# A change to a kernel

A Trainium2 kernel in raw Bass. Each change is traced through the code before it is run; then its result is given, and at the end why.

## The inputs

From the reference program:

~~~python
kernel_name = 'mk_early_fusion_d1_tok_img768_r4_15b259'
~~~

The reference program's inputs, by name, type and shape:

~~~text
x: float32 [32, 224, 224, 3]
txt: float32 [32, 77, 192]
L0_tok_W: float32 [192, 768]
L0_tok_b: float32 [192]
L0_tok_cls_token: float32 [1, 1, 192]
L0_tok_pos_embed: float32 [1, 197, 192]
L0_attn_Wq: float32 [192, 192]
L0_attn_bq: float32 [192]
L0_attn_Wk: float32 [192, 192]
L0_attn_bk: float32 [192]
L0_attn_Wv: float32 [192, 192]
L0_attn_bv: float32 [192]
L0_attn_Wo: float32 [192, 192]
L0_attn_bo: float32 [192]
L0_ffn_Wsc: float32 [192, 4]
L0_ffn_bsc: float32 [4]
L0_ffn_W1c: float32 [4, 192, 768]
L0_ffn_b1c: float32 [4, 768]
L0_ffn_W2c: float32 [4, 768, 192]
L0_ffn_b2c: float32 [4, 192]
L0_ffn_Wsu: float32 [192, 4]
L0_ffn_bsu: float32 [4]
L0_ffn_W1u: float32 [4, 192, 768]
L0_ffn_b1u: float32 [4, 768]
L0_ffn_W2u: float32 [4, 768, 192]
L0_ffn_b2u: float32 [4, 192]
~~~

## The kernel

This version passes the check below. Parts that the changes do not touch are left out, as marked.

~~~python
from contextlib import ExitStack
import numpy as np
import concourse.bass as bass
# ... lines 4 to 9 stand in the diff
AX = mybir.AxisListType
P = 128
B = 32
D = 192
NPATCH, NTXT = 196, 77
S = 1 + NPATCH + NTXT
HEADS, HD = 12, 16
GROUPS, GH = 3, 4
TT = 3
TOFF = [0, 128, 256]
TLEN = [128, 128, S - 256]
IMG1 = 1 + NPATCH - 128
KC = 96
EC = 6
EPS = 1e-5
BIG = -1e30
PARTS = 6
KS_ROWS = PARTS * HD
KROWS = KS_ROWS + 3
SCALE = 0.25
Q2 = S - 32
NE = 8
FREE = 1
LOOPED = B - 4
FF = 768
NX = 4
N = B * S
CAP = N // NX
COLS = B * TT
ROWS = 256
CT = (N + NX * (ROWS - 1)) // ROWS
UT = (N - CAP + NX * (ROWS - 1)) // ROWS
DEPTH = 4
TILES = -(-(CT + UT) // DEPTH) * DEPTH
FC = FF // P
W1O, W2O, B1O, B2O = 0, 2 * FF, 2 * FF + FC * D, 2 * FF + FC * D + FC
WCOLS = B2O + D
RU, RC = D + 2, 2 * D + 2
NOWHERE = 2.0 ** 14
KTH = max(CT, UT) + 2
# ... lines 50 to 59 left out
class Batch:
    def __init__(self, half, par):
        self.half, self.par, self.n = half, par, half * 2 + par
    def next(self):
        return Batch(self.half + self.par, 1 - self.par)
class Turn:
# ... lines 66 to 72 left out
    def in_max_banks(self, u=None):
        return self.mids * (HEADS // 2) + self.pres * 2 + (0 if u is None else (HEADS // 2 if self.mid else 0) + u // 4)
# ... lines 75 to 78 left out
    def before(self, use=None):
        k = self.uses.index(use) // 2 if use else 0
        return self.ats * (len(AT) // 2) + self.mids * (len(MID) // 2) + self.pres * (len(PRE) // 2) + self.news * (len(NEW) // 2) + k
def rounds(eng, body):
# ... lines 83 to 86 left out
    with eng.Fori(0, B // 2 - 2) as half:
        for par in range(2):
            at = Batch(half, par)
            body(Turn(at, at.next(), at.next().next(), at.next().next().next()))
# ... lines 91 to 94 left out
        self.eng, self.sem, self.at, self.mid, self.pre = eng, sem, at, mid, pre
# ... lines 96 to 107 left out
def attention(nc, A, logits, h2_d, xn2_d, xc_d, xu_d):
    ctx = ExitStack()
    with ctx:
        def sb(name, shape, dt=F32):
            return ctx.enter_context(nc.sbuf_tensor(name, shape, dt))
        def ps(name, shape, dt=F32):
            return ctx.enter_context(nc.psum_tensor(name, shape, dt))
        def sem(name):
            return ctx.enter_context(nc.semaphore(name))
# ... lines 117 to 126 left out
        w_qkv = sb("w_qkv", [KC + 1, 2, 3 * D])
        w_o = sb("w_o", [KC + 1, 2, D])
        w_r = sb("w_r", [KC + 1, 2, NE])
# ... lines 130 to 137 left out
        xnT = sb("xnT", [KC + 1, 2, S])
# ... lines 139 to 145 left out
        V = [sb(f"V{i}", [P, TT, HEADS, 32]) for i in range(2)]
# ... lines 147 to 156 left out
        attT = sb("attT", [KC + 1, 2, S])
        h2 = [sb(f"hh{i}", [P, TT, D]) for i in range(2)]
        xn2 = [sb(f"xn2{i}", [P, TT, D]) for i in range(2)]
        xn2T = sb("xn2T", [KC + 1, 2, S])
        padding = sb("padding", [P, ROWS // P, RC])
        SP_ = [ps(f"scores{i}", [P, 512]) for i in range(3)]
        MP = [ps(f"maxs{i}", [P, 512]) for i in range(2)]
        UP = ps("attn", [P, 512])
        G = [ps(f"gen{i}", [P, 512]) for i in range(2)]
# ... lines 166 to 198 left out
        apart = {e: sem(f"apart_{i}") for i, e in enumerate((nc.sync.engine, nc.gpsimd.engine, nc.vector.engine, nc.tensor.engine))}
# ... lines 200 to 208 left out
        def _(sp):
# ... lines 210 to 218 left out
            def body(t):
                if not t.pre and not t.at:
                    for b in (t.new, t.new.next()):
# ... lines 222 to 224 left out
                if t.new and not (isinstance(t.new.n, int) and t.new.n == B - 1):
                    for e in g_emptied:
                        wait_apart(sp, e, t.before())
                    load_x(t.new.next())
# ... lines 229 to 256 left out
        def _(pe):
# ... lines 258 to 266 left out
            def embed(t, k):
# ... lines 268 to 272 left out
                for c in range(EC):
                    mm = pe.matmul(G[g][0:m, 0:D], xT[b.par][:, c, cols], w_emb[:, c, :], start=(c == 0), stop=(c == EC - 1))
                mm.then_inc(g_filled[g], 1)
# ... lines 276 to 287 left out
            def maxs2(t, j):
# ... lines 289 to 291 left out
                for i in range(GH):
                    head, rows = GH * j + i, slice(32 * i, 32 * i + 32)
                    pe.matmul(G[g][rows, 0:S], q[r, head, Q2:S], k[r, head, :], start=True, stop=False, skip_group_check=True)
                    mm = pe.matmul(G[g][rows, Q2:S], identb[0:32, 0:32], mask_qk[0:32, 0:32], start=False, stop=True,
                                   tile_position=(0, 32 * i), skip_group_check=True)
                mm.then_inc(g_filled[g], 1)
            def turn_tokens(t, src, use):
                c = int(use[-1])
                g = fill(t, use)
                for k in range(TT):
                    mm = pe.transpose(G[g][0:KC, TOFF[k]:TOFF[k] + TLEN[k]], src[0:TLEN[k], k, c * KC:(c + 1) * KC],
                                      ident[0:TLEN[k], 0:TLEN[k]])
                mm.then_inc(g_filled[g], 1)
            def turn_max(t):
# ... lines 306 to 308 left out
                for k in range(TT):
                    mm = pe.transpose(Gb[g][0:3 * HEADS, k * P:(k + 1) * P], nmp[:, k].rearrange("p h r -> p (h r)"), identb[:])
                mm.then_inc(g_filled[g], 1)
            def project_in(t, *uses):
                for use in uses:
# ... lines 314 to 318 left out
                    pe.matmul(o, xnT[0:KC, 1, tok], w_qkv[0:KC, 1, cols], start=False, stop=True).then_inc(g_filled[g], 1)
            def turn_parts(t, u):
# ... lines 321 to 329 left out
                for i in range(3):
                    for k in range(TT):
                        mm = pe.transpose(bank[0:KS_ROWS, i * S + TOFF[k]:i * S + TOFF[k] + TLEN[k]],
                                          stk[0:TLEN[k], k, 3 * u + i, :, :].rearrange("p a d -> p (a d)"),
                                          identb[0:TLEN[k], 0:TLEN[k]])
                mm.then_inc(filled, 1)
# ... lines 336 to 354 left out
            def values(t, j):
# ... lines 356 to 359 left out
                for k, (lo, n, at) in enumerate(((0, S, 0), (P, 146, S), (2 * P, TLEN[2], 420))):
                    for i in range(GH):
                        rows = TLEN[k]
                        mm = pe.matmul(UP[32 * i:32 * i + 32, lo:S], V[b.par][0:rows, k, GH * j + i, :],
                                       pt[0:rows, i, at:at + n], start=(k == 0), stop=(k == 2),
                                       tile_position=(0, 32 * i), skip_group_check=True)
                mm.then_inc(u_filled, 1)
            def turn_values(t, k):
                if k == 0:
                    pe.wait_ge(u_read, t.at.n * GROUPS + GROUPS + FREE)
                for j in range(GROUPS):
                    mm = pe.transpose(SP_[k][0:TLEN[k], j * P:(j + 1) * P], Usb[:, j, TOFF[k]:TOFF[k] + TLEN[k]], ident[:])
                mm.then_inc(ut_filled, 1)
            def project(t):
                have(t, ("at0", "at1"), "o0")
                for use, tiles in (("o0", (0, 1)), ("o1", (2,))):
                    g = fill(t, use)
                    for k in tiles:
# ... lines 378 to 380 left out
                        mm = pe.matmul(o, attT[0:KC, 1, tok], w_o[0:KC, 1, :], start=False, stop=True)
                    mm.then_inc(g_filled[g], 1)
            def route(t):
# ... lines 384 to 386 left out
                pe.matmul(SP_[0][0:NE, 0:S], w_r[0:KC, 1, :], xn2T[0:KC, 1, :], start=False, stop=True).then_inc(r_filled, 1)
# ... lines 388 to 437 left out
        def copy_parts(eng, t, u, bank):
            dst = (QS if u < 4 else KS)[t.pre.par][0:KS_ROWS, 3 * (u % 4):3 * (u % 4) + 3, :]
            src = bank[0:KS_ROWS, 0:3 * S].rearrange("p (h s) -> p h s", s=S)
            if eng is nc.scalar:
                return eng.activation(dst, src, ACT.Copy)
            return eng.tensor_copy(dst, src)
        @block.scalar
        def _(act):
# ... lines 446 to 451 left out
            def copy_tokens(t, use, dst):
                g, c = take(t, use), int(use[-1])
                act.activation(dst[0:KC, c, :], G[g][0:KC, 0:S], ACT.Copy).then_inc(g_emptied[g], 1)
            def pairs(t, k):
# ... lines 456 to 459 left out
                act.activation(stk[0:n, k, 0:HEADS, 0:3, :], q.broadcast_to([n, HEADS, 3, HD]), ACT.Copy)
                act.activation(stk[0:n, k, HEADS:2 * HEADS, 0:4:3, :], kk.broadcast_to([n, HEADS, 2, HD]), ACT.Copy)
                act.activation(stk[0:n, k, HEADS:2 * HEADS, 5:6, :], kk, ACT.Copy).then_inc(part0, 1)
            def pairs1(t, k):
# ... lines 464 to 467 left out
                act.activation(stk[0:n, k, 0:HEADS, 3:5, :], q.broadcast_to([n, HEADS, 2, HD]), ACT.Copy)
                act.activation(stk[0:n, k, HEADS:2 * HEADS, 1:5:3, :], kk.broadcast_to([n, HEADS, 2, HD]), ACT.Copy).then_inc(part1, 1)
# ... lines 470 to 478 left out
            def attended(t, j):
                act.wait_ge(u_filled, t.at.n * GROUPS + j + 1)
                act.activation(Usb[:, j, :], UP[:, 0:S], ACT.Copy).then_inc(u_read, 1)
            def values_out(t, k):
                g = take(t, f"v{k}")
                act.activation(V[t.pre.par][0:TLEN[k], k, :, 0:HD],
                               G[g][0:TLEN[k], 0:D].rearrange("p (h d) -> p h d", d=HD), ACT.Copy).then_inc(g_emptied[g], 1)
            def body(t):
# ... lines 487 to 499 left out
                if t.mid:
                    g = take(t, "mT")
                    act.activation(mT[:], Gb[g][0:3 * HEADS, 0:TT * P].rearrange("p (t q) -> p t q", q=P), ACT.Copy).then_inc(g_emptied[g], 1)
# ... lines 503 to 519 left out
        def _(pool):
# ... lines 521 to 524 left out
            def pad(rows, width, tile):
                dst = rows[bass.ds(tile * ROWS, ROWS), :].rearrange("(p t) d -> p t d", p=P)
# ... lines 527 to 558 left out
        def _(dve):
# ... lines 560 to 564 left out
            for x in (xnT, attT, xn2T):
                dve.memset(x[KC:KC + 1, :, :], 1.0).then_inc(consts_set, 1)
# ... lines 567 to 579 left out
            def norm(src, dst, which, ready, b):
# ... lines 581 to 590 left out
                def scale():
                    dve.wait_ge(rstd_ready[which], b.n + 1)
                    for i in range(TT):
                        n = TLEN[i]
                        ins = dve.tensor_scalar(dst[0:n, i, :], src[0:n, i, :], mv[0:n, which, i, 0:1],
                                                rstd[0:n, which, i:i + 1], ALU.subtract, ALU.mult)
# ... lines 597 to 608 left out
            def max_parts(t):
# ... lines 610 to 616 left out
                a2 = st.done(dve.tensor_tensor(nmd[:], nm[:], p0, ALU.subtract))
# ... lines 618 to 620 left out
                dve.tensor_tensor(p2, nmd[:], p1, ALU.subtract).then_inc(nmax_ready, 1)
# ... lines 622 to 629 left out
            def second(t, k):
                n = TLEN[k]
                dve.wait_ge(part0, t.pre.n * TT + k + 1)
                dve.tensor_tensor(d1[0:n, k, :].rearrange("p (h d) -> p h d", d=HD),
                                  rr[0:n, k, :].rearrange("p (h d) -> p h d", d=HD), stk[0:n, k, :, 0, :],
                                  ALU.subtract).then_inc(diff1, 1)
            def third(t, k):
# ... lines 637 to 639 left out
                dve.tensor_tensor(stk[0:n, k, 0:HEADS, 5, :], dd[:, 0:HEADS], stk[0:n, k, 0:HEADS, 3, :], ALU.subtract)
                dve.tensor_tensor(stk[0:n, k, HEADS:2 * HEADS, 2, :], dd[:, HEADS:2 * HEADS],
                                  stk[0:n, k, HEADS:2 * HEADS, 1, :], ALU.subtract).then_inc(parts_ready, 1)
# ... lines 643 to 695 left out
                    stats()
                    aggr()
                if pre:
                    rotate(t, 2)
                if b:
                    scale()
                if pre:
                    second(t, 0)
                    second(t, 1)
                if t.new:
                    embedded(t, 0)
                if pre:
                    second(t, 2)
                    third(t, 0)
                    third(t, 1)
                if t.new:
                    embedded(t, 1)
                if pre:
                    third(t, 2)
                if b:
                    dve.wait_ge(r_filled, b.n + 1)
                    dve.tensor_copy(logits[:, b.n, :], SP_[0][0:NE, 0:S]).then_inc(r_read, 1)
                if pre:
                    for u in (1, 3, 5, 7):
                        i = u // 2 % 2
                        dve.wait_ge(m_filled[i], t.in_max_banks(u) + 1)
                        copy_parts(dve, t, u, Mb[i]).then_inc(m_read[i], 1)
                st.end()
            rounds(dve, body)
class Tile:
    def __init__(self, quad, i, search=False, settle=False, spread=False, unique=False):
        self.opens = i == 0 and (unique or isinstance(quad, int) and quad == 0)
        self.closes = i == DEPTH - 1 and (unique or isinstance(quad, int) and quad == SWITCH)
        self.quad, self.i, self.n = quad, i, quad * DEPTH + i
        self.par = i % 2
        self.search, self.settle, self.spread = search, settle, spread
        self.unique = self.n >= CT if isinstance(quad, int) else unique
        self.number = self.n if isinstance(quad, int) else None
    def before(self, k):
        quad, i = (self.quad, self.i - k) if self.i >= k else (self.quad - 1, self.i - k + DEPTH)
# ... lines 736 to 741 stand in the diff
SPREAD_END = SPREAD + B // 2 // DEPTH
LAST_QUAD = TILES // DEPTH - 1
assert SPREAD_END <= SWITCH
assert 2 * DEPTH * SEARCH >= 27
def tiles(eng, body, load_end):
    def straight(quad, **kind):
        for i in range(DEPTH):
            body(Tile(quad, i, **kind))
    def loop(a, b, **kind):
        with eng.Fori(a, b) as quad:
            for i in range(DEPTH):
                body(Tile(quad, i, **kind))
    straight(0, search=True)
    loop(1, SEARCH, search=True)
    straight(SETTLE, settle=True)
    straight(SPREAD, spread=True)
    loop(SPREAD + 1, SPREAD_END, spread=True)
    for quad in range(SPREAD_END, SWITCH + 1):
        straight(quad)
    end = load_end(eng)
    with eng.Fori(SWITCH + 1, LAST_QUAD + 1) as quad:
        with eng.If(quad * DEPTH < end):
            for i in range(DEPTH):
                body(Tile(quad, i, unique=True))
        with eng.Else():
            eng.nop()
def experts(nc, A, logits, h2_d, xn2_d, xc_d, xu_d, out):
    ctx = ExitStack()
    with ctx:
        def sb(name, shape, dt=F32):
            return ctx.enter_context(nc.sbuf_tensor(name, shape, dt))
        def ps(name):
            return ctx.enter_context(nc.psum_tensor(name, [P, 512], F32))
        def sem(name):
            return ctx.enter_context(nc.semaphore(name))
        def sems(name, n=DEPTH):
            return [sem(f"{name}{i}") for i in range(n)]
        consts = sb("route_consts", [P, CWIDTH])
        C, at = {}, 0
        for name, n in CONSTS.items():
            C[name] = consts[:, at:at + n]
            at += n
        by_token = sb("by_token", [P, COLS, NE])
        before = sb("before", [P, P])
        ones = sb("ones", [P, P])
        eye = sb("eye", [P, P])
        z = sb("z", [P, COLS, 2, NX])
        ez = sb("ez", [P, COLS, 2, NX])
        mx = sb("mx", [P, COLS, 2])
        total = sb("total", [P, COLS, 2])
        pmax = sb("pmax", [P, COLS, 2])
        OH = sb("OH", [P, 2, NX, COLS])
        key = sb("key", [P, NX, COLS])
        T = sb("T", [P, NX])
        cand = sb("cand", [P, NX])
        step = sb("step", [P, 1])
        gain = sb("gain", [P, NX])
        part = sb("part", [P, NX])
        need = sb("need", [P, NX])
        flag = sb("flag", [P, NX, COLS])
        tie = sb("tie", [P, NX, COLS])
        run_ = sb("run", [P, NX, COLS])
        rk = sb("rk", [P, NX, COLS])
        posf = sb("posf", [P, COLS])
        drop = sb("drop", [P, COLS])
        more = sb("more", [P, NX, KTH])
        nt = sb("nt", [P, NX])
        first = sb("first", [P, NX])
        first_row = sb("first_row", [P, NX])
        tcmp = sb("tcmp", [P, TILES, NX - 1])
        tex = sb("tex", [P, TILES])
        pos = sb("pos", [P, 2, COLS], U32)
        meta = sb("meta", [P, 2, COLS, 2])
        wrow = sb("wrow", [P, TILES], U32)
        end_tile = sb("end_tile", [1, 1], U32)
        end_stored = sb("end_stored", [1, 1], U32)
        end_f = sb("end_f", [1, 1])
        quads_f = sb("quads_f", [1, TILES // DEPTH])
        tok = sb("tok", [P, 4, TT, RC])
        idx = sb("idx", [P, 4, TT], U32)
        widx = [sb(f"widx{i}", [P, 1], U32) for i in range(DEPTH)]
# ... lines 823 to 829 stand in the diff
        Y = [sb(f"Y{i}", [P, ROWS // P, D]) for i in range(DEPTH)]
        xt_ps, y_ps, cnt_ps, in_col, of_col = (ps(f"{x}_ps") for x in ("xt", "y", "cnt", "in_col", "of_col"))
        h_ps = [ps(f"h_ps{i}") for i in range(3)]
        r_in = sem("r_in")
        z_ready, e_ready = sem("z_ready"), sem("e_ready")
        turned_in = sem("turned_in")
        v = sem("v_steps")
        part_ready, counted = sem("part_ready"), sem("counted")
        ranks_in, ranks_out = sem("ranks_in"), sem("ranks_out")
        placed = sem("placed")
        tok_in = sems("tok_in")
        idx_ready = sem("idx_ready")
        tok_out = sems("tok_out")
        apart = {e: sem(f"apart_x{i}") for i, e in enumerate((nc.sync.engine, nc.gpsimd.engine, nc.vector.engine))}
        def wait_apart(eng, semaphore, value):
            eng.wait_ge(semaphore, value)
            eng.sem_inc(apart[eng.engine], 1)
        made = 0
        def done(ins):
            nonlocal made
            made += 1
            ins.then_inc(v, 1)
            nc.vector.wait_ge(v, made)
        dve = nc.vector
        bc = lambda x, shape: x.broadcast_to(shape)
        by_e = lambda x: bc(x.rearrange("p (e a) -> p e a", a=1), [P, NX, COLS])
        by_c = lambda x: bc(x.rearrange("p (a c) -> p a c", a=1), [P, NX, COLS])
        over_e = lambda x: x.rearrange("p e c -> p c e")
        flat = lambda x: x.rearrange("p e c -> p (e c)")
        def column_ranks(k):
            n = NX * COLS
            def scan():
                dve.wait_ge(ranks_out, k + 1)
                done(dve.tensor_tensor_scan(flat(run_[:]), C["seg"], of_col[:, 0:n], 0.0, ALU.mult, ALU.add))
            return [scan,
                    lambda: done(dve.tensor_tensor(flat(rk[:]), flat(run_[:]), of_col[:, 0:n], ALU.subtract)),
                    lambda: done(dve.tensor_tensor(flat(rk[:]), flat(rk[:]), in_col[:, 0:n], ALU.add))]
        def place(kind, tile0, last_tile):
            cnt = run_[:, :, COLS - 1]
            n = last_tile - tile0
# ... lines 870 to 872 left out
            steps_ = [
# ... lines 874 to 877 left out
                lambda: done(dve.tensor_tensor(first[:], first[:], nt[:], ALU.subtract)),
                lambda: done(dve.tensor_scalar(first_row[:], first[:], float(-row0), float(ROWS), ALU.add, ALU.mult)),
# ... lines 880 to 887 left out
            if kind == 1:
                quads = C["tile"][0:1, 0:TILES:DEPTH]
                steps_ += [
# ... lines 891 to 894 left out
                    lambda: done(dve.tensor_scalar(end_stored[:], end_f[:], float(SWITCH + 1), 32.0, ALU.max, ALU.mult))]
            return steps_
        with nc.Block() as block:
            @block.sync
            def _(sp):
# ... lines 900 to 902 left out
                def load(buf, n, quad):
                    if not isinstance(quad, int):
                        wait_apart(sp, tok_out[buf], quad * (16 * TT))
# ... lines 906 to 910 left out
                with sp.Fori(1, B // 4) as quad:
                    for i in range(4):
                        load(i, quad * 4 + i, quad)
            @block.gpsimd
            def _(pool):
                pool.wait_ge(placed, 1)
                def send(buf, n, quad):
                    if not isinstance(quad, int):
                        wait_apart(pool, tok_out[buf], quad * (16 * TT))
# ... lines 920 to 922 left out
                    wait_apart(pool, tok_in[buf], quad * 64 + 64)
                    for k in range(TT):
                        r = slice(0, TLEN[k])
                        pool.indirect_dma_start(xc_d[:, :], bass.IndirectOffsetOnAxis(idx[r, buf, k:k + 1], 0), tok[r, buf, k, :],
                                                None, bounds_check=CT * ROWS - 1, oob_is_err=False).then_inc(tok_out[buf], 16)
                for i in range(4):
                    send(i, i, 0)
                with pool.Fori(1, B // 4) as quad:
                    for i in range(4):
                        send(i, quad * 4 + i, quad)
# ... lines 933 to 939 left out
            def _(pe):
                pe.wait_ge(r_in, 48)
                for b in range(B):
                    bank = (in_col, of_col)[b // (B // 2)]
                    for k in range(TT):
                        at = (b % (B // 2) * TT + k) * NE
                        mm = pe.transpose(bank[0:TLEN[k], at:at + NE], logits[:, b, TOFF[k]:TOFF[k] + TLEN[k]], eye[0:NE, 0:NE])
                mm.then_inc(turned_in, 1)
# ... lines 948 to 951 left out
            def _(dve):
                last = lambda x: bc(x.rearrange("p c (s a) -> p c s a", a=1), [P, COLS, 2, NX])
                order = bc(C["rank"].rearrange("p (a b e) -> p a b e", a=1, b=1), [P, COLS, 2, NX])
                for x, value in ((ones, 1.0), (T, 0.0), (step, 1.0)):
                    done(dve.memset(x[:], value))
                for x in base:
                    done(dve.memset(x[:], 0.0))
                dve.wait_ge(r_in, 48)
                done(dve.memset(by_token[:], 0.0))
                dve.wait_ge(turned_in, 1)
                for half, bank in enumerate((in_col, of_col)):
                    n = COLS // 2
                    src = bank[:, 0:n * NE].rearrange("p (b t e) -> p b t e", t=TT, e=NE)
                    dst = by_token[:, half * n:(half + 1) * n, :].rearrange("p (b t) e -> p b t e", t=TT)
                    dve.tensor_copy(dst[:, :, 0:2, :], src[:, :, 0:2, :])
                    ins = dve.tensor_copy(dst[0:TLEN[2], :, 2, :], src[0:TLEN[2], :, 2, :])
                done(ins)
                lg = by_token[:].rearrange("p c (s e) -> p c s e", s=2)
                done(dve.tensor_reduce(mx[:], lg, AX.X, ALU.max))
                dve.tensor_tensor(z[:], lg, last(mx), ALU.subtract).then_inc(z_ready, 1)
                dve.wait_ge(e_ready, 1)
                done(dve.tensor_reduce(total[:], ez[:], AX.X, ALU.add))
                done(dve.reciprocal(mx[:], total[:]))
                done(dve.tensor_tensor(ez[:], ez[:], last(mx), ALU.mult))
                done(dve.tensor_reduce(pmax[:], ez[:], AX.X, ALU.max))
                done(dve.tensor_tensor(z[:], ez[:], last(pmax), ALU.is_equal))
                done(dve.tensor_tensor(z[:], z[:], order, ALU.mult))
                done(dve.tensor_reduce(total[:], z[:], AX.X, ALU.max))
                done(dve.tensor_tensor(OH[:].rearrange("p s e c -> p c s e"), last(total), order, ALU.is_equal))
                done(dve.tensor_tensor(OH[:, 0], OH[:, 0], by_c(C["valid"]), ALU.mult))
                dve.sem_inc(ranks_in, 1)
                done(dve.tensor_tensor(OH[:, 1], OH[:, 1], by_c(C["valid"]), ALU.mult))
                done(dve.tensor_tensor(key[:], OH[:, 0], by_c(pmax[:, :, 0]), ALU.mult))
                done(dve.reciprocal(mx[:], pmax[:]))
                done(dve.tensor_tensor(meta[:, :, :, 0].rearrange("p s c -> p c s"), pmax[:], mx[:], ALU.mult))
                for kind in range(2):
                    done(dve.tensor_copy(meta[:, kind, :, 1], C["ids"]))
                for f in column_ranks(0) + place(0, 0, CT):
                    f()
                done(dve.tensor_copy(pos[:, 0, :], posf[:]))
                dve.sem_inc(placed, 1)
        w_in = sems("w_in")
        rows_in = sems("rows_in")
# ... lines 995 to 1001 stand in the diff
        spread_in = sems("spread_in")
        spread_out = sems("spread_out")
        spread_ready = sem("spread_ready")
        block = ctx.enter_context(nc.Block())
        def spread_images(t):
            for u in range(2):
                k = 2 * t.i + u
                yield (t.quad - SPREAD) * (2 * DEPTH) + k, k % 4, (t.quad - SPREAD) * 2 + k // 4
        out_rows = out.rearrange("b s d -> (b s) d")
        unique_rows = (TILES - CT) * ROWS
        def load_end(eng):
            if eng is not nc.vector:
                eng.wait_ge(placed, 2)
            return eng.value_load(end_tile[0:1, 0:1], min_val=0, max_val=TILES)
        @block.sync
        def _(sp):
            def body(t):
                if t.spread:
                    for n, buf, use in spread_images(t):
                        if not (isinstance(use, int) and use == 0):
                            wait_apart(sp, spread_out[buf], use * (16 * TT))
                        sp.dma_start(tok[:, buf, 0:2, 0:D], xn2_d[n, 0:2 * P, :].rearrange("(t p) d -> p t d", p=P)).then_inc(spread_in[buf], 16)
                        sp.dma_start(tok[0:TLEN[2], buf, 2, 0:D], xn2_d[n, 2 * P:S, :]).then_inc(spread_in[buf], 16)
                if t.at_least(DEPTH):
                    wait_apart(sp, y_ready, t.n - (DEPTH - 1))
                if t.unique:
                    if t.number == CT:
                        for e in spread_out:
                            sp.wait_ge(e, B // 4 * 16 * TT)
                    sp.dma_start(X[t.i][:, :, 0:RU], xu_d[bass.ds((t.n - CT) * ROWS, ROWS), :].rearrange("(t p) d -> p t d", p=P)
                                 ).then_inc(rows_in[t.i], 16)
                else:
                    sp.dma_start(X[t.i][:], xc_d[bass.ds(t.n * ROWS, ROWS), :].rearrange("(t p) d -> p t d", p=P)).then_inc(rows_in[t.i], 16)
            tiles(sp, body, load_end)
        @block.gpsimd
        def _(pool):
            def send(t):
                for k in range(ROWS // P):
                    pool.indirect_dma_start(out_rows, bass.IndirectOffsetOnAxis(ids[t.i][:, k:k + 1], 0), Y[t.i][:, k, :],
                                            None, bounds_check=N - 1, oob_is_err=False).then_inc(y_out[t.i], 16)
            def numbers(t):
                if t.at_least(DEPTH):
                    wait_apart(pool, y_out[t.i], t.quad * 32)
                wait_apart(pool, rows_in[t.i], t.quad * 16 + 16)
                pool.tensor_copy(ids[t.i][:], X[t.i][:, :, D + 1]).then_inc(ids_ready, 1)
                if t.unique:
                    wait_apart(pool, ids_ready, t.n + 1)
                    if t.number == CT:
                        for n in range(SWITCH * DEPTH, CT):
                            wait_apart(pool, y_ready, n + 1)
                            send(Tile(SWITCH, n % DEPTH))
                        for i, e in enumerate(y_out):
                            pool.wait_ge(e, len(range(i, CT, DEPTH)) * 32)
                    for k in range(ROWS // P):
                        pool.indirect_dma_start(base[t.i][:, k, :], None, out_rows, bass.IndirectOffsetOnAxis(ids[t.i][:, k:k + 1], 0),
                                                bounds_check=N - 1, oob_is_err=False).then_inc(base_in[t.i], 16)
            def spread(t):
                for n, buf, use in spread_images(t):
                    if not (isinstance(use, int) and use == 0):
                        wait_apart(pool, spread_out[buf], use * (16 * TT))
                    pool.tensor_copy(idx[:, buf, :], pos[:, 1, bass.ds(n * TT, TT)])
                    pool.tensor_copy(tok[:, buf, :, D:D + 2], meta[:, 1, bass.ds(n * TT, TT), :]).then_inc(spread_ready, 1)
                    wait_apart(pool, spread_ready, n + 1)
                    wait_apart(pool, spread_in[buf], use * 32 + 32)
                    for k in range(TT):
                        r = slice(0, TLEN[k])
                        pool.indirect_dma_start(xu_d[:, :], bass.IndirectOffsetOnAxis(idx[r, buf, k:k + 1], 0), tok[r, buf, k, 0:RU],
                                                None, bounds_check=unique_rows - 1, oob_is_err=False).then_inc(spread_out[buf], 16)
            def body(t):
                if t.at_least(DEPTH):
                    wait_apart(pool, y_ready, t.n - (DEPTH - 1))
                pool.tensor_copy(widx[t.i][:], wrow[:, bass.ds(t.n, 1)]).then_inc(widx_ready, 1)
                wait_apart(pool, widx_ready, t.n + 1)
                pool.indirect_dma_start(W[t.i][:, :], None, A["experts"], bass.IndirectOffsetOnAxis(widx[t.i][:, 0:1], 0)).then_inc(w_in[t.i], 16)
                if t.number is not None and t.number >= DEPTH or t.number is None and not t.unique:
# ... lines 1077 to 1083 stand in the diff
                if t.closes:
                    numbers(t.before(1))
                    numbers(t)
                    for i in range(DEPTH):
                        if t.number is None or i >= CT % DEPTH:
                            wait_apart(pool, y_ready, t.quad * DEPTH + (i + 1))
                            send(Tile(t.quad, i))
            tiles(pool, body, load_end)
            stored = pool.value_load(end_stored[0:1, 0:1], min_val=32, max_val=32 * TILES // DEPTH)
            for e in y_out:
                pool.wait_ge(e, stored)
        @block.tensor
        def _(pe):
            def turn(t):
                pe.wait_ge(rows_in[t.i], t.quad * 16 + 16)
                if t.at_least(1):
                    pe.wait_ge(xt_ready, t.n)
                for c in range(2):
                    for k in range(ROWS // P):
                        mm = pe.transpose(xt_ps[0:KC, c * ROWS + k * P:c * ROWS + (k + 1) * P],
                                          X[t.i][:, k, c * KC:(c + 1) * KC], eye[:])
                mm.then_inc(xt_filled, 1)
            def up(t, chunks):
# ... lines 1107 to 1115 stand in the diff
                if t.at_least(1):
                    pe.wait_ge(y_ready, t.n)
                for k in range(ROWS // P):
                    for f in range(FC):
                        mm = pe.matmul(y_ps[:, k * D:(k + 1) * D], Gl[t.par][:, f, k * P:(k + 1) * P],
                                       W[t.i][:, W2O + f * D:W2O + (f + 1) * D], start=(f == 0), stop=(f == FC - 1))
                mm.then_inc(y_filled, 1)
            def ranks(k, src):
                pe.wait_ge(ranks_in, k + 1)
                pe.matmul(in_col[:, 0:NX * COLS], before[:], flat(src), start=True, stop=True)
                pe.matmul(of_col[:, 0:NX * COLS], ones[:], flat(src), start=True, stop=True).then_inc(ranks_out, 1)
            def count(n):
                pe.wait_ge(part_ready, n + 1)
                pe.matmul(cnt_ps[:, 0:NX], ones[:], part[:], start=True, stop=True).then_inc(counted, 1)
            def body(t):
                if t.opens:
                    turn(t)
                if not t.closes:
# ... lines 1134 to 1139 stand in the diff
                up(t, range(5, FC))
                if not t.opens:
                    down(t.before(1))
                if t.search:
                    count(t.n * 2 + 1)
                if t.number == SETTLE * DEPTH:
                    ranks(1, tie)
                if t.number == SETTLE * DEPTH + 1:
                    ranks(2, OH[:, 1])
                if t.closes:
                    down(t)
            tiles(pe, body, load_end)
# ... lines 1152 to 1158 stand in the diff
                for f in range(FC):
# ... lines 1160 to 1165 stand in the diff
            nonlocal made
            def turned(t):
# ... lines 1168 to 1174 stand in the diff
                dve.tensor_tensor(Yb[:], y_ps[:, 0:ROWS // P * D].rearrange("p (t d) -> p t d", d=D), b2, ALU.add).then_inc(yb_ready, 1)
                dve.wait_ge(ids_ready, t.n + 1)
                if t.at_least(DEPTH):
                    dve.wait_ge(y_out[t.i], t.quad * 32)
                if t.unique:
                    first = SWITCH + (t.i < CT % DEPTH)
                    dve.wait_ge(base_in[t.i], (t.quad - first) * 32 + 32)
                dve.wait_ge(yb_ready, t.n + 1)
                for k in range(ROWS // P):
                    more_ = base[t.i][:, k, :] if t.unique else X[t.i][:, k, D + 2:RC]
                    ins = dve.scalar_tensor_tensor(Y[t.i][:, k, :], Yb[:, k, :], X[t.i][:, k, D:D + 1], more_, ALU.mult, ALU.add)
                ins.then_inc(y_ready, 1)
            start = made
            def test(k, step0):
                dve.tensor_scalar(cand[:], T[:], step[:, 0:1], None, ALU.add).then_inc(v, 1)
                dve.wait_ge(v, step0 + 1)
                dve.tensor_tensor(flag[:], key[:], by_e(cand[:]), ALU.is_ge).then_inc(v, 1)
                dve.wait_ge(v, step0 + 2)
                dve.tensor_reduce(part[:], flag[:], AX.X, ALU.add).then_inc(part_ready, 1)
            def take(k, step0):
                dve.wait_ge(counted, k + 1)
                dve.tensor_scalar(gain[:], cnt_ps[:, 0:NX], float(CAP), step[:, 0:1], ALU.is_ge, ALU.mult).then_inc(v, 1)
                dve.wait_ge(v, step0 + 3)
                dve.tensor_scalar(step[:], step[:], 0.5, None, ALU.mult).then_inc(v, 1)
                dve.tensor_tensor(T[:], T[:], gain[:], ALU.add).then_inc(v, 1)
                dve.wait_ge(v, step0 + 5)
            def ties():
                done(dve.tensor_tensor(flag[:], key[:], by_e(T[:]), ALU.is_gt))
                dve.tensor_reduce(part[:], flag[:], AX.X, ALU.add).then_inc(part_ready, 1)
                done(dve.tensor_tensor(tie[:], key[:], by_e(T[:]), ALU.is_equal))
                done(dve.tensor_tensor(tie[:], tie[:], OH[:, 0], ALU.mult))
                dve.sem_inc(ranks_in, 1)
            def drops():
                dve.wait_ge(counted, 2 * DEPTH * SEARCH + 1)
                done(dve.tensor_scalar(need[:], cnt_ps[:, 0:NX], -1.0, float(CAP), ALU.mult, ALU.add))
                for f in column_ranks(1):
                    f()
                done(dve.tensor_tensor(rk[:], rk[:], by_e(need[:]), ALU.is_ge))
                done(dve.tensor_tensor(rk[:], rk[:], tie[:], ALU.mult))
                done(dve.tensor_tensor(flag[:], key[:], by_e(T[:]), ALU.is_lt))
                done(dve.tensor_tensor(flag[:], flag[:], OH[:, 0], ALU.mult))
                done(dve.tensor_tensor(flag[:], flag[:], rk[:], ALU.add))
                done(dve.tensor_reduce(drop[:], over_e(flag[:]), AX.X, ALU.add))
                done(dve.tensor_tensor(OH[:, 1], OH[:, 1], by_c(drop[:]), ALU.mult))
                dve.sem_inc(ranks_in, 1)
            unique_place = column_ranks(2) + place(1, CT, TILES) + [
                lambda: done(dve.tensor_scalar(drop[:], drop[:], -float(unique_rows), float(unique_rows), ALU.mult, ALU.add)),
                lambda: done(dve.tensor_tensor(pos[:, 1, :], posf[:], drop[:], ALU.add)),
                lambda: dve.sem_inc(placed, 1)]
            def body(t):
# ... lines 1225 to 1230 stand in the diff
                    if t.number != 0:
                        take(t.n * 2 - 1, t.n * 10 + (start - 5))
                    test(t.n * 2, t.n * 10 + start)
                    take(t.n * 2, t.n * 10 + start)
                    test(t.n * 2 + 1, t.n * 10 + (start + 5))
                if t.number == SETTLE * DEPTH:
                    take(t.n * 2 - 1, t.n * 10 + (start - 5))
                    made = start + 10 * t.n
                    ties()
                if t.number == SETTLE * DEPTH + 1:
                    drops()
                if t.number == SETTLE * DEPTH + 2:
                    for f in unique_place[:8]:
                        f()
                if t.number == SETTLE * DEPTH + 3:
                    for f in unique_place[8:]:
# ... lines 1247 to 1252 stand in the diff
def build(nc, A, out):
    ctx = ExitStack()
    with ctx:
        def sb(name, shape, dt=F32):
            return ctx.enter_context(nc.sbuf_tensor(name, shape, dt))
        logits = sb("logits", [NE, B, S])
        h2_d = nc.dram_tensor("h2_d", [B, S, D], F32).ap()
        xn2_d = nc.dram_tensor("xn2_d", [B, S, D], F32).ap()
        xc_d = nc.dram_tensor("xc_d", [CT * ROWS, RC], F32).ap()
        xu_d = nc.dram_tensor("xu_d", [(TILES - CT) * ROWS, RU], F32).ap()
        attention(nc, A, logits, h2_d, xn2_d, xc_d, xu_d)
        experts(nc, A, logits, h2_d, xn2_d, xc_d, xu_d, out)
    return nc
IN_NAMES = ["xT", "txt", "ident", "masks", "cosw", "sinw", "base", "biasb", "w_emb", "w_qkv", "w_o", "w_r", "rconsts", "before", "experts"]
def layout(I):
    a = {k: np.asarray(v) for k, v in I.items()}
    side, pp = 14, 16
    x = a["x"].reshape(B, side, pp, side, pp, 3).transpose(0, 5, 2, 4, 1, 3).reshape(B, EC, P, NPATCH)
    xT = np.zeros((B, P, EC, NPATCH + 1), np.float32)
    xT[:, :, :, 1:] = x.transpose(0, 2, 1, 3)
    o = {"xT": xT, "txt": a["txt"]}
    o["ident"] = np.eye(P, dtype=np.float32)
    i = np.arange(P)
    later = np.where(i[None, :] > i[:, None], BIG, 0.0)
    o["masks"] = np.stack([later, later.T], 1).astype(np.float32)
    inv = (1.0 / np.float32(10000.0) ** (np.arange(D // 2, dtype=np.float32) * np.float32(2.0) / np.float32(D))).astype(np.float32)
    ang = (np.arange(TT * P, dtype=np.float32)[:, None] * inv[None, :]).astype(np.float32)
    cos = np.repeat(np.cos(ang).astype(np.float32), 2, 1)
    sin = np.repeat(np.sin(ang).astype(np.float32), 2, 1) * np.tile(np.float32([-1, 1]), D // 2)
    tiles = lambda t: np.ascontiguousarray(np.tile(t, (1, 2)).reshape(TT, P, 2 * D).transpose(1, 0, 2)).astype(np.float32)
    o["cosw"], o["sinw"] = tiles(cos), tiles(sin)
    pos = np.zeros((2 * P, D), np.float32)
    pos[:NPATCH + 1] = a["L0_tok_pos_embed"][0]
    bias = np.tile(a["L0_tok_b"], (2 * P, 1))
    bias[0] = a["L0_tok_cls_token"][0, 0]
    o["base"] = np.ascontiguousarray(pos.reshape(2, P, D).transpose(1, 0, 2))
    o["biasb"] = np.ascontiguousarray(bias.reshape(2, P, D).transpose(1, 0, 2))
    o["w_emb"] = np.ascontiguousarray(a["L0_tok_W"].T.reshape(EC, P, D).transpose(1, 0, 2))
    def chunks(w, bias):
        c = np.zeros((KC + 1, 2, w.shape[1]), np.float32)
        c[:KC, 0], c[:KC, 1], c[KC, 0] = w[:KC], w[KC:], bias
# ... lines 1294 to 1299 left out
    c = dict(valid=(tok < S), ids=(col // TT * S + tok), seg=np.tile(col > 0, (P, NX)), rank=np.tile(NX - np.arange(NX), (P, 1)),
             kth=np.tile(ROWS * np.arange(KTH), (P, 1)), tile=np.tile(np.arange(TILES), (P, 1)), lane=lane, one=np.ones((P, NX)))
# ... lines 1302 to 1304 left out
    for i, kind in enumerate("cu"):
        w[i, :, :KC, W1O:W2O] = a[f"L0_ffn_W1{kind}"].reshape(NX, 2, KC, FF).transpose(0, 2, 1, 3).reshape(NX, KC, 2 * FF)
        w[i, :, :, W2O:B1O] = a[f"L0_ffn_W2{kind}"].reshape(NX, FC, P, D).transpose(0, 2, 1, 3).reshape(NX, P, FC * D)
        w[i, :, :, B1O:B2O] = a[f"L0_ffn_b1{kind}"].reshape(NX, FC, P).transpose(0, 2, 1)
# ... lines 1309 to 1323 left out
~~~

## The check

Each version is built for the chip and then run in the instruction-level simulator with its race detector on. The run must end, and the outputs must be finite and agree with the reference within bounds. A version can fail by a data race, a semaphore race, a deadlock, NaN or inf, wrong values, a read of memory that it has not written, or a refusal by the build. The simulator fills memory that was never written with NaN and refuses most reads of bytes that still belong to an earlier tile. The race detector takes semaphore waits and drains, with what follows from them, as order. Queue order serves between TensorE's matmuls and transposes, except in the row-tile case below; on another engine it does not order a compute instruction's write after an earlier compute instruction's read, whatever the distance. It also counts as data races, when nothing orders them, two engines on one PSUM bank and 32-partition quadrant, reads included; two matmuls from different row tiles of one tiling mode into one bank and quadrant; and two Pool instructions in which different Q7 cores both read or both write the same 16 partitions, the cores being counted from each operand's start partition. A wait on an engine's compute instruction covers its earlier compute instructions. Most reads of SBUF or PSUM bytes last written under another tensor's name are refused, padding included.

## Change 1, to the kernel above

~~~diff
--- before.py
+++ after.py
@@ -4,6 +4,7 @@
 from concourse import mybir
 F32 = mybir.dt.float32
 BF16 = mybir.dt.bfloat16
+F32R = mybir.dt.float32r
 U32 = mybir.dt.uint32
 ALU = mybir.AluOpType
 ACT = mybir.ActivationFunctionType
@@ -736,6 +737,10 @@
         return Tile(quad, i, unique=self.unique)
     def next(self):
         return Tile(self.quad + (self.i + 1) // DEPTH, (self.i + 1) % DEPTH)
+    def ahead(self):
+        if self.i >= 2 and (self.number is None and self.unique or self.number is not None and self.quad == SWITCH):
+            return None
+        return Tile(self.quad + (self.i + 2) // DEPTH, (self.i + 2) % DEPTH)
     def at_least(self, n):
         return self.number is None or self.number >= n
 SEARCH, SETTLE, SPREAD, SWITCH = 4, 4, 5, CT // DEPTH
@@ -823,7 +828,10 @@
         ids = [sb(f"ids{i}", [P, ROWS // P], U32) for i in range(DEPTH)]
         W = [sb(f"W{i}", [P, WCOLS]) for i in range(DEPTH)]
         X = [sb(f"X{i}", [P, ROWS // P, RC]) for i in range(DEPTH)]
-        XT = [sb(f"XT{i}", [KC, 2, ROWS]) for i in range(2)]
+        XTh = [sb(f"XTh{i}", [KC, 2, ROWS], F32R) for i in range(2)]
+        XTl = [sb(f"XTl{i}", [KC, 2, ROWS], F32R) for i in range(2)]
+        Wh = [sb(f"Wh{i}", [KC, 2 * FF], F32R) for i in range(2)]
+        Wl = [sb(f"Wl{i}", [KC, 2 * FF], F32R) for i in range(2)]
         Gl = [sb(f"Gl{i}", [P, FC, ROWS]) for i in range(2)]
         base = [sb(f"base_rows{i}", [P, ROWS // P, D]) for i in range(DEPTH)]
         Yb = sb("Yb", [P, ROWS // P, D])
@@ -995,7 +1003,8 @@
         widx_ready = sem("widx_ready")
         ids_ready = sem("ids_ready")
         base_in = sems("base_in")
-        xt_filled, xt_ready = sem("xt_filled"), sem("xt_ready")
+        xt_filled, xh_ready, xt_ready = sem("xt_filled"), sem("xh_ready"), sem("xt_ready")
+        wh_ready, wl_ready = sem("wh_ready"), sem("wl_ready")
         h_filled, g_ready = sem("h_filled"), sem("g_ready")
         y_filled, yb_ready, y_ready = sem("y_filled"), sem("yb_ready"), sem("y_ready")
         y_out = sems("y_out")
@@ -1077,7 +1086,7 @@
                     send(Tile(t.quad - 1, t.i))
                 if t.i >= 2 or t.at_least(2) and not (t.number is None and t.unique):
                     numbers(t.before(2))
-                if t.number == SPREAD * DEPTH - 1:
+                if t.number == SPREAD * DEPTH:
                     pool.wait_ge(placed, 2)
                 if t.spread:
                     spread(t)
@@ -1107,9 +1116,10 @@
                 for f in chunks:
                     if not (t.number == 0 and f < 3):
                         pe.wait_ge(g_ready, t.n * FC + (f - 2))
-                    for c in range(2):
-                        mm = pe.matmul(h_ps[f % 3][:, 0:ROWS], W[t.i][0:KC, c * FF + f * P:c * FF + (f + 1) * P],
-                                       XT[t.par][:, c, :], start=(c == 0), stop=(c == 1))
+                    products = [(w, x, c) for c in range(2) for w, x in ((Wh, XTh), (Wh, XTl), (Wl, XTh))]
+                    for k, (w, x, c) in enumerate(products):
+                        mm = pe.matmul(h_ps[f % 3][:, 0:ROWS], w[t.par][:, c * FF + f * P:c * FF + (f + 1) * P],
+                                       x[t.par][:, c, :], start=(k == 0), stop=(k == len(products) - 1))
                     mm.then_inc(h_filled, 1)
             def down(t):
                 pe.wait_ge(g_ready, t.n * FC + FC)
@@ -1134,6 +1144,7 @@
                     turn(t.next())
                 pe.wait_ge(w_in[t.i], t.quad * 16 + 16)
                 pe.wait_ge(xt_ready, t.n + 1)
+                pe.wait_ge(wl_ready, t.n + 1)
                 up(t, range(5))
                 if t.search or t.number == SETTLE * DEPTH:
                     count(t.n * 2)
@@ -1152,7 +1163,15 @@
         @block.scalar
         def _(act):
             act = nc.scalar
+            def split(t):
+                if t.at_least(2):
+                    act.wait_ge(h_filled, (t.n - 1) * FC)
+                act.wait_ge(w_in[t.i], t.quad * 16 + 16)
+                act.activation(Wh[t.par][:], W[t.i][0:KC, W1O:W2O], ACT.Copy).then_inc(wh_ready, 1)
             def body(t):
+                if t.opens:
+                    split(t)
+                    split(t.next())
                 act.wait_ge(w_in[t.i], t.quad * 16 + 16)
                 if t.at_least(2):
                     act.wait_ge(y_filled, t.n - 1)
@@ -1160,6 +1179,8 @@
                     act.wait_ge(h_filled, t.n * FC + f + 1)
                     act.activation(Gl[t.par][:, f, :], h_ps[f % 3][:, 0:ROWS], ACT.Gelu,
                                    bias=W[t.i][:, B1O + f:B1O + f + 1]).then_inc(g_ready, 1)
+                if t.ahead():
+                    split(t.ahead())
             tiles(act, body, load_end)
         @block.vector
         def _(dve):
@@ -1168,7 +1189,13 @@
                 dve.wait_ge(xt_filled, t.n + 1)
                 if t.at_least(2):
                     dve.wait_ge(h_filled, (t.n - 1) * FC)
-                dve.tensor_copy(XT[t.par][:], xt_ps[0:KC, :].rearrange("p (c t) -> p c t", c=2)).then_inc(xt_ready, 1)
+                xt = xt_ps[0:KC, :].rearrange("p (c t) -> p c t", c=2)
+                dve.tensor_copy(XTh[t.par][:], xt).then_inc(xh_ready, 1)
+                dve.wait_ge(xh_ready, t.n + 1)
+                dve.tensor_tensor(XTl[t.par][:], xt, XTh[t.par][:], ALU.subtract).then_inc(xt_ready, 1)
+            def split(t):
+                dve.wait_ge(wh_ready, t.n + 1)
+                dve.tensor_tensor(Wl[t.par][:], W[t.i][0:KC, W1O:W2O], Wh[t.par][:], ALU.subtract).then_inc(wl_ready, 1)
             def finish(t):
                 dve.wait_ge(y_filled, t.n + 1)
                 b2 = W[t.i][:, B2O:B2O + D].rearrange("p (a d) -> p a d", a=1).broadcast_to([P, ROWS // P, D])
@@ -1225,6 +1252,8 @@
                 nonlocal made
                 if t.opens:
                     turned(t)
+                    split(t)
+                    split(t.next())
                 if not t.closes:
                     turned(t.next())
                 if t.search:
@@ -1247,6 +1276,8 @@
                         f()
                 if not t.opens:
                     finish(t.before(1))
+                if t.ahead():
+                    split(t.ahead())
                 if t.closes:
                     finish(t)
             tiles(dve, body, load_end)
~~~

### Trace

1. The diff, in order.
 - `F32R` dtype name.
 - `Tile.ahead()`: tile n+2, or None for `i >= 2` in dynamic unique quads and in quad `SWITCH`.
 - `XT` removed; `XTh`, `XTl` ([96, 2, 256] x 2) and `Wh`, `Wl` ([96, 1536] x 2) added.
 - Semaphores `xh_ready`, `wh_ready`, `wl_ready`.
 - Pool's `wait_ge(placed, 2)` moves from tile 19 to 20.
 - `up`: six matmuls per chunk into `h_ps[f % 3]` instead of two.
 - PE waits `wl_ready` before `up`.
 - ScalarE `split` writes `Wh`; it runs at opening tiles and, where `ahead()` is not None, at the end of the body.
 - VectorE `turned` writes `XTh` then `XTl`; its `split` writes `Wl`, at opening and after `finish(t.before(1))`.

2. Constants. N = 8768, CT = 9788 // 256 = 38, UT = 7596 // 256 = 29, TILES = 68, SWITCH = 9, CT % DEPTH = 2, WCOLS = 2886.

3. Does SBUF hold it? Bytes per partition: W 46176, X 12352, XTh and XTl 8192, Wh and Wl 24576, Gl 12288, base 6144, Yb 1536, Y 6144: 117408. Route constants about 2.8K, by_token 3072, before/ones/eye 1536, z and ez 6144, mx/total/pmax 2304, OH 3072, key 1536, flag/tie/run/rk 6144, tok 18528, posf/drop/more/tcmp/tex/pos/meta/wrow and small ones about 5.3K: about 168K bytes. `logits` adds 32*274*4 = 35072, giving about 203000. The Trainium skill's SBUF page puts the usable size near 208 KiB, 212992 bytes. Roughly 10000 bytes remain, so it fits.

4. Operand legality. The stationary operand is [96, 128] and the moving one [96, 256], both F32R at partition 0. The output is fp32, 256 columns in one bank. VectorE's `XTl` subtract has one PSUM input (`xt`) and one SBUF input. The `Wl` subtract has two SBUF inputs, both starting at partition 0, so no quadrant mismatch arises. ScalarE writes F32R to SBUF. Every matmul operand in `up` is F32R, with no fp32 mixed in, and the producers write F32R directly. `start` is true for k = 0 and `stop` for k = 5 only, so each group is one chain.

5. Values. The products are Wh·XTh + Wh·XTl + Wl·XTh for c = 0, 1; only Wl·XTl is missing, a second-order term. If writing F32R rounds, the low parts carry the remainder. If it does not, Wl and XTl are zero and the result is a plain reduced-precision product. Routing is decided by `logits` beforehand, so no decision hangs on it. An error here is small in the gelu input.

6. Order on `XTh`/`XTl`. Tile t waits `h_filled >= (t.n - 1) * FC`, which is the last chunk of tile t-2. At t = 5: 24 increments, tiles 0 to 3 complete. PE has then read XTh[1] and XTl[1]. Is VectorE's own earlier read of XTh[1], in tile 3's subtract, ordered before the new write? PE waited `xt_ready >= 4` before tile 3's `up`, and that increment sits on the subtract; the `h_filled` wait carries it. The read-after-write inside tile t is closed by `dve.wait_ge(xh_ready, t.n + 1)`.

7. `xt_ps` is now read twice. PE's next `turn` waits `xt_ready >= t.n`, and `xt_ready` moved to the second reader. VectorE's copy comes earlier and is covered. No bank overlap between PE and VectorE.

8. Order on `Wh`. ScalarE waits `h_filled >= (t.n - 1) * FC` for `t.at_least(2)`, so PE's reads of tile t-2 are over. VectorE's read of Wh in tile t-2 is covered too, because PE waited `wl_ready >= t.n - 1` before that `up`. VectorE reads Wh after `wh_ready >= t.n + 1`. Splits run in order 0, 1, 2, 3, so the counts name the right tile.

9. Order on `Wl`. VectorE itself has no `h_filled` wait in `split`. Can it overwrite Wl while PE reads it? `wh_ready >= t.n + 1` comes from a ScalarE instruction issued after that `h_filled` wait, so it follows. The same wait carries `w_in` for VectorE's read of W.

10. W slots. Pool reloads W[t.i] after `y_ready >= t.n - 3`, i.e. `finish(t-4)`. VectorE's split(t-4) ran in body t-6, ahead of it, and it had waited for ScalarE's split. Both new readers of W are covered.

11. Deadlock at start. ScalarE split(0), split(1) need W loads 0 and 1 only. VectorE: turned(0), split(0), split(1), turned(1), tests. PE: turn(0), turn(1), waits, up(0), count(0), the rest, count(1). VectorE's split(2) comes after test 1 is issued. It needs ScalarE's split(2), after all of up(0), and Pool's load 2, whose body waits for no `y_ready`. No cycle.

12. Middle. VectorE body t ends with split(t+2). Pool's load t+2 needs `y_ready >= t - 1`, finish(t-2), done in VectorE body t-1. Between, Pool body t+1 holds send(t-3) and numbers(t-1), whose needs are older. ScalarE split(t+2) needs up(t), which needs `wl_ready >= t+1` from VectorE body t-2. PE's down(t-1), needed by finish(t-1), has no new wait except the one for tile t. It closes.

13. The moved wait. With the wait left at 19, VectorE body 18's split(20) would need Pool body 20 while Pool waited on `placed`, set in body 19. At 20 Pool loads W for tile 20 and does numbers(18) first, then waits. VectorE body 19 reaches `unique_place[8:]` before finish(18) and split(21), so `placed` is set. `spread(20)` reads `pos[:, 1]` still after the wait.

14. Does the earlier `wrow[:, 20]` read race with the placement of tiles 38 and up? `place(1, CT, TILES)` starts in body 18. Its `wrow` line is left out; its range arguments are 38 to 68, and column 20 is outside them.

15. The end of the straight part. Tiles 36 and 37 have ahead 38 and 39; 38 and 39 return None. Load 39 needs `y_ready >= 36`, finish(35) in body 36, before split(39) in body 37. Pool's numbers(38), which waits `y_ready` 37 and 38, follows both loads.

16. Dynamic unique quads, e.g. quad 10. The opening splits 40 and 41 wait `h_filled` 234 and 240; tiles 0 to 39 give 240. Tiles 40 and 41 split 42 and 43; 42 and 43 split none. Each tile is split once on both engines. A skipped quad makes no increment and no wait. In the search loop, the last trip quad 3 gives `Tile(4, 0)` and `Tile(4, 1)`, and the straight quad 4 does not open, so none is doubled.

17. Unwritten memory. `Wh[:]`, `Wl[:]`, `XTh[:]`, `XTl[:]` are each wholly written before PE's `xt_ready`/`wl_ready` waits pass. The source `W[..][0:KC, W1O:W2O]` is filled by the load over all its partitions.

18. Weighing. No fault was met. The riskiest new access is VectorE's write of Wl[par] without a direct `h_filled` wait, closed by `dve.wait_ge(wh_ready, t.n + 1)` behind ScalarE's `act.wait_ge(h_filled, (t.n - 1) * FC)`. What remains is the F32R rounding and the builder's view of it. The forecast is a pass.

Verdict before the run: it passes the check (chance of passing: 82 in 100).

### Result

The version passed the check.

## Why change 1 passed

A near version deadlocked:

~~~text
DeadlockException: Deadlock detected!
simulate(): machine quiescent with 42 timeline(s) still parked — deadlock:
  core 0 I-10259: parked on SemWait { wait: SyncWait { sync_type: semaphore, id: 189, ant_name: Some("wh_ready"), wait_mode: sem_ge_imm, wait_value: Some(21), wait_reg: None }, receive_overhead_ns: 7 }
  core 0 I-5351: parked on SemWait { wait: SyncWait { sync_type: semaphore, id: 204, ant_name: Some("spread_out0"), wait_mode: sem_ge_imm, wait_value: Some(48), wait_reg: None }, receive_overhead_ns: 0 }
[cut]
~~~

From that version to this one:

~~~diff
--- before.py
+++ after.py
@@ -1087,5 +1087,5 @@
                 if t.i >= 2 or t.at_least(2) and not (t.number is None and t.unique):
                     numbers(t.before(2))
-                if t.number == SPREAD * DEPTH - 1:
+                if t.number == SPREAD * DEPTH:
                     pool.wait_ge(placed, 2)
                 if t.spread:
~~~

The place most easily broken was Pool's wait for the unique placement. In body 18 VectorE ends with `split(t.ahead())`, i.e. `split(20)`, which waits `wh_ready` >= 21. ScalarE's `split(20)` waits `w_in[0]` at 5 * 16 + 16 = 96, raised only by Pool's gather in body 20. The second `placed` increment is the last entry of `unique_place[8:]`, which VectorE issues in body 19.

With `if t.number == SPREAD * DEPTH - 1:` Pool stopped in body 19, before that gather. The cycle was VectorE on `wh_ready`, ScalarE on `w_in[0]`, Pool on `placed`, VectorE. The printed wait, `wh_ready` with value 21, fits it exactly. The `spread_out0` wait of 48 is likely SP's at tile 22 (use 1, 16 * 3), a consequence. The message prints no engine names and is cut.

With `SPREAD * DEPTH`, Pool body 20 gathers W first and waits afterwards, still before `spread(t)` reads `pos[:, 1]` and `meta[:, 1]`. The gather's own wait, `y_ready` >= 17, is met by `finish(16)` in body 17. Before the change VectorE needed nothing from tile 20's weights in body 18, so a wait at tile 19 was harmless.

The deciding rule comes from the code: an engine's program stops at an unmet wait, so a wait must not precede the load that its own increment depends on.

On a chip. No chip run of this version is shown, and a pass in the simulator leaves that open.

The trace in hindsight. The forecast was right. Step 13 decided it: it names the exact cycle of the near version, "VectorE body 18's split(20) would need Pool body 20 while Pool waited on `placed`", and the order that avoids it. Recounted, the buffer sizes, tile numbers and semaphore values hold.

Step 14 rests on a left-out line, the write of `wrow`, and infers its range from the arguments of `place`; the pass settles that no race was reported there in the simulator. Step 5 leaves open whether F32R writes round; the pass shows the values within bounds, not which case holds. Step 3's total is an estimate, since the width of `route_consts` is set in lines left out and the small tensors are rounded; the build accepted it.

To carry over. When a change makes an engine consume data two tiles ahead, recheck each wait that stands before the load of that data on the loading engine: the increment it waits for must not come after the new consumer's wait.
